# A change to a kernel

A Trainium2 kernel in Tile. Each change is traced through the code before it is run; then its result is given, and at the end why.

## The inputs

The reference program's inputs, by name, type and shape:

~~~text
x: float32 [64, 256, 256]
adj: float32 [64, 256, 256]
L0_gnn_W_ioux: float32 [512, 256]
L0_gnn_b_ioux: float32 [512]
L0_gnn_W_iouh: float32 [512, 256]
L0_gnn_b_iouh: float32 [512]
L0_gnn_W_coux: float32 [256, 256]
L0_gnn_b_coux: float32 [256]
L0_gnn_W_couh: float32 [256, 256]
L0_gnn_b_couh: float32 [256]
L1_gnn_W: float32 [256, 256]
L1_gnn_b: float32 [256]
L2_gnn_Wv: float32 [256, 256]
L2_gnn_bv: float32 [256]
L2_gnn_Wk: float32 [256, 256]
L2_gnn_bk: float32 [256]
L2_gnn_Wq: float32 [256, 256]
L2_gnn_bq: float32 [256]
L2_gnn_Wo: float32 [256, 256]
L2_gnn_bo: float32 [256]
L3_gnn_Wq: float32 [256, 256]
L3_gnn_bq: float32 [256]
L3_gnn_Wk: float32 [256, 256]
L3_gnn_bk: float32 [256]
L3_gnn_Wv: float32 [256, 256]
L3_gnn_bv: float32 [256]
L3_gnn_Wo: float32 [256, 256]
L3_gnn_bo: float32 [256]
~~~

## The kernel

This version passes the check below. Parts that the changes do not touch are left out, as marked.

~~~python
import math
from contextlib import ExitStack
import concourse.bass as bass
import concourse.tile as tile
from concourse import mybir
from concourse.masks import make_identity
from concourse._compat import with_exitstack
F32 = mybir.dt.float32
BF16 = mybir.dt.bfloat16
AF = mybir.ActivationFunctionType
ALU = mybir.AluOpType
AX = mybir.AxisListType
NEG = 9000000000000000.0
EPS = 1e-5
FMAX = 3.0e38
P = 128
def _load_w(nc, pool, w, name):
    t = pool.tile([P, 2, w.shape[1]], F32, name=name)
    nc.scalar.dma_start(t, w.rearrange("(k p) n -> p k n", p=P))
    return t
def _load_row(nc, pool, b, name):
    n = b.shape[0]
    t = pool.tile([P, n], F32, name=name)
    nc.scalar.dma_start(t, b.unsqueeze(0).to_broadcast([P, n]))
    return t
def _load_col(nc, t, b):
    with nc.allow_non_contiguous_dma(reason="bias vector across partitions"):
        nc.scalar.dma_start(t, b.rearrange("(c p) -> p c", p=P))
def _load_wT(nc, tmp, psum, w, ident, dst, name):
    n = w.shape[0] // P
    nat = tmp.tile([P, n, 256], F32, name=f"nat_{name}")
    nc.sync.dma_start(nat, w.rearrange("(c p) d -> p c d", p=P))
    for c in range(n):
        pt = psum.tile([P, 2, P], F32, tag="wt", name=f"wt_{name}_{c}")
        for k in range(2):
            nc.tensor.transpose(pt[:, k, :], nat[:, c, k * P:(k + 1) * P], ident)
        nc.vector.tensor_copy(dst(c), pt)
def _split_bf16(nc, pool, dst, src, name):
    shape = list(src.shape)
    rest = pool.tile(shape, F32, name=f"{name}_rest")
    nc.vector.tensor_copy(rest, src)
    for s in range(3):
        part = pool.tile(shape, BF16, name=f"{name}_{s}")
        nc.vector.tensor_copy(part, rest)
        if s < 2:
            back = pool.tile(shape, F32, name=f"{name}_back{s}")
            nc.vector.tensor_copy(back, part)
            nc.vector.tensor_sub(rest, rest, back)
        nc.sync.dma_start(dst[s:s + 1], part)
def _recurrence(tc, ident, Hd, x, adj, W_ioux, b_ioux, W_iouh, b_iouh, W_coux, b_coux, W_couh, b_couh):
    nc = tc.nc
    B, N, D = x.shape
    T = 32
    NB = N // T
    U = 8
    LAG = U + 1
    W = 2 * T
    GB = 8
    XB = 4
    NG = B // 4
    HB = B // 2
    FAR = (2, 4, 4, 4, 4, 4, 3, 4)
    with ExitStack() as ctx:
        const = ctx.enter_context(tc.tile_pool(name="r_const", bufs=1))
        WxT = const.tile([P, 2, 2, 3, P], F32, name="WxT")
        WhT = const.tile([P, 2, 2, 3, P], F32, name="WhT")
        bias3 = const.tile([3, 2, 3, P], BF16, name="bias3")
        ones3 = const.tile([3, B], BF16, name="ones3")
        tri = const.tile([P, P], F32, name="tri")
        window = [const.tile([P, T], F32, name=f"window{w}") for w in range(2)]
        dinv = const.tile([P, N], F32, name="dinv")
        Hw = const.tile([P, HB, D], F32, name="Hw")
        def ring(lo, hi):
            while lo < hi:
                end = min(hi, (lo // W + 1) * W)
                yield lo, end, lo % W
                lo = end
        with tc.tile_pool(name="r_setup", bufs=1) as tmp, tc.tile_pool(
            name="r_setup_ps", bufs=2, space=bass.MemoryType.PSUM
        ) as tps:
            for WT, wi, wc, s in ((WxT, W_ioux, W_coux, "x"), (WhT, W_iouh, W_couh, "h")):
                _load_wT(nc, tmp, tps, wi, ident, lambda c: WT[:, :, c % 2, c // 2 * 2, :], "i" + s)
                _load_wT(nc, tmp, tps, wc, ident, lambda c: WT[:, :, c, 1, :], "c" + s)
            bx, bh = (tmp.tile([1, 2, 3, P], F32, name=f"bias_{s}") for s in "xh")
            for t, bi, bc in ((bx, b_ioux, b_coux), (bh, b_iouh, b_couh)):
                for g in range(2):
                    nc.scalar.dma_start(
                        t[:, :, 2 * g, :],
                        bi[g * D:(g + 1) * D].rearrange("(c d) -> c d", c=2).unsqueeze(0),
                    )
                nc.scalar.dma_start(t[:, :, 1, :], bc.rearrange("(c d) -> c d", c=2).unsqueeze(0))
            nc.vector.tensor_add(bx, bx, bh)
            _split_bf16(nc, tmp, bias3, bx, "bias")
            span = tmp.tile([W, T // U, U], F32, name="span")
            nc.gpsimd.memset(span, 1.0)
# ... lines 96 to 99 left out
            for w in range(2):
                first = (w * T - W + T // 2) % W
                for lo, hi, at in ring(first, first + W):
                    for g in range(2):
                        nc.sync.dma_start(
                            window[w][g * W + at:g * W + at + hi - lo],
                            span[lo - first:hi - first].rearrange("p a u -> p (a u)"),
                        )
        nc.vector.memset(ones3, 1.0)
        nc.gpsimd.memset(Hw, 0.0)
        nc.gpsimd.memset(tri, 1.0)
# ... lines 111 to 114 left out
        dram = ctx.enter_context(tc.tile_pool(name="r_dram", bufs=2, space=bass.MemoryType.DRAM))
        Us = dram.tile([2, B, N, P], F32, name="Us", bufs=1)
        def x_product(pb, at, A, Xs):
            for jc, (a, xs) in enumerate(zip(A, Xs)):
                nc.tensor.matmul(
                    pb[:, at, :], a, xs, start=(jc == 0), stop=(jc == len(A) - 1)
                )
        def x_out(half, b, ub):
            for c in range(2):
                nc.sync.dma_start(
                    Us[c, b:b + 4, half * P:(half + 1) * P, :].rearrange("b i f -> i b f"),
                    ub[:, :, c * P:(c + 1) * P],
                )
        with tc.tile_pool(name="r_first", bufs=2) as tmp, tc.tile_pool(
            name="r_first_ps", bufs=4, space=bass.MemoryType.PSUM
        ) as tps:
            for g in range(0, B, GB):
                A = tmp.tile([P, 2, GB, P], F32, tag="A", name=f"xA_{g}")
                Xs = tmp.tile([P, 2, GB, D], F32, tag="X", name=f"xX_{g}")
                for jc in range(2):
                    rows = slice(jc * P, (jc + 1) * P)
                    nc.sync.dma_start(A[:, jc], adj[g:g + GB, rows, 0:P].rearrange("b j i -> j b i"))
                    nc.scalar.dma_start(Xs[:, jc], x[g:g + GB, rows, :].rearrange("b j d -> j b d"))
                nc.gpsimd.tensor_mul(
                    A[:, 0], A[:, 0], tri.unsqueeze(1).to_broadcast([P, GB, P])
                )
                for n in range(0, GB, 4):
                    ub = tmp.tile([P, 4, D], F32, tag="ub", name=f"xu_{g}_{n}")
                    for e in range(0, 4, 2):
                        pb = tps.tile([P, 2, D], F32, tag="x", name=f"xp_{g}_{n}_{e}")
                        for q in range(2):
# ... lines 146 to 149 left out
                            )
                        (nc.vector.tensor_copy if e else nc.scalar.copy)(ub[:, e:e + 2, :], pb)
                    x_out(0, g + n, ub)
        blk = ctx.enter_context(tc.tile_pool(name="r_blk", bufs=2))
        stream = ctx.enter_context(tc.tile_pool(name="r_stream", bufs=2))
        work = ctx.enter_context(tc.tile_pool(name="r_work", bufs=2))
        ps = ctx.enter_context(tc.tile_pool(name="r_ps", bufs=1, space=bass.MemoryType.PSUM))
        copies = []
        loads = []
        transfers = {}
        def next_of(queue, n):
            if queue:
                queue.pop(0)(n)
        def copy_later(out, in_, then=None):
            def f(n):
                nc.scalar.copy(out, in_)
                if then:
                    then(n)
            copies.append(f)
        def load_later(out, in_):
            begun = []
            def f(n):
                nc.scalar.dma_start(out, in_)
                begun.append(n)
            loads.append(f)
            return begun
        def at_step(n, f):
            transfers.setdefault(n, []).append(f)
        def base_bank(shape, name):
            return ps.tile(shape, F32, tag="base", name=name, bufs=3)
        def degrees(k):
            R = 4
            HT = T // 2
            deg = work.tile([P, HT], F32, tag="deg", name=f"deg_{k}")
            for r in range(0, HT, R):
                rows = stream.tile([P, R, N], F32, tag="rows", name=f"rows_{k}_{r}", bufs=1)
                for h in range(2):
                    at = k * T + h * HT + r
                    nc.sync.dma_start(rows[h * B:(h + 1) * B], adj[:, at:at + R, :])
                yield
                for e in range(0, R, 2):
# ... lines 191 to 194 left out
            zero = work.tile([P, HT], F32, tag="deg0", name=f"deg0_{k}")
# ... lines 196 to 201 left out
            for h in range(2):
                at = k * T + h * HT
                for c in range(2):
                    nc.sync.dma_start(dinv[c * B:(c + 1) * B, at:at + HT], deg[h * B:(h + 1) * B])
        def sums_in(a):
            sums[a] = ACC = blk.tile([P, U, P], F32, tag="ACC", name=f"ACC_{a}", bufs=4)
            nc.sync.dma_start(
                ACC, Us[:, :, a * U:(a + 1) * U, :].rearrange("c b i f -> (c b) i f")
            )
        def x_side():
            def load(g):
                A = stream.tile([P, XB, P], F32, tag="xA", name=f"xA2_{g}")
                Xs = stream.tile([P, XB, D], F32, tag="xX", name=f"xX2_{g}")
                last = None
                for to, of in ((A, adj[g:g + XB, P:N, P:N]), (Xs, x[g:g + XB, P:N, :])):
                    last = load_later(to, of.rearrange("b j d -> j b d"))
                return A, Xs, last
            def cut(tile, lo, n):
                A, _, last = tile
                while not last:
                    next_of(loads, n)
                nc.gpsimd.tensor_mul(
                    A[:, lo:lo + 2], A[:, lo:lo + 2], tri.unsqueeze(1).to_broadcast([P, 2, P])
                )
# ... lines 226 to 228 left out
            for g in range(0, B, XB):
                A, Xs, last = tiles.pop(0)
                ub = stream.tile([P, 4, D], F32, tag="ub", name=f"xu2_{g}")
# ... lines 232 to 258 left out
        def early_load(got=[]):
            _, k, lo, hi, t = early.pop(0)
            rows = hi - lo
            if t == 0:
                Es[k, lo] = dram.tile([2, NG, 4, T, P], F32, name=f"Es_{k}_{lo}", bufs=1)
            Hs = stream.tile([P, GB, D], F32, tag="Hs", name=f"Hs_{k}_{lo}_{t}", bufs=4)
# ... lines 265 to 267 left out
            if t % 2 == 0:
                A = stream.tile([P, 2 * GB, T], F32, tag="A", name=f"A_{k}_{lo}_{t}")
# ... lines 270 to 273 left out
                got[:] = [A]
            early_in.append((last, k, lo, hi, t, Hs, *got))
        def early_ahead(n):
            if len(early_in) < 4 and early and early[0][0] <= n:
                if early[0][1] * T < P or not x_left:
                    early_load()
        def early_fill(n):
            if early_pb:
                pb, e = early_pb.pop(), 1
            else:
                if not early_in or not all(f and n > f[0] + 1 for f in early_in[0][0]):
                    return False
                _, k, lo, _, t = early_in[0][0:5]
                pb, e = base_bank([P, 2, D], f"early_{k}_{lo}_{t}"), 0
                early_pb.append(pb)
            _, k, lo, hi, t, Hs, A = early_in[0]
            for q in range(4):
                nc.tensor.matmul(
                    pb[q * T:(q + 1) * T, e, :], A[0:hi - lo, t % 2 * GB + e * 4 + q, :],
                    Hs[0:hi - lo, e * 4 + q, :], start=True, stop=True,
                )
            if e:
                early_in.pop(0)
                if t % 2 == 0:
                    early_ub[:] = [stream.tile([P, 4, D], F32, tag="ub", name=f"eu_{k}_{lo}_{t}")]
                ub = early_ub[0]
                def store():
                    for c in range(2):
                        nc.sync.dma_start(
                            Es[k, lo][c, 2 * t - 2:2 * t + 2].rearrange("n q i f -> (q i) n f"),
                            ub[:, :, c * P:(c + 1) * P],
                        )
                copy_later(
                    ub[:, t % 2 * 2:t % 2 * 2 + 2, :], pb,
                    (lambda n: at_step(n + 1, store)) if t % 2 else None,
                )
            return True
        def early_in_part(first):
            k, i = divmod(first, T)
            for (kk, lo), E in Es.items():
                if kk == k:
                    part = blk.tile([P, U, P], F32, tag="early", name=f"early_sb_{first}_{lo}")
                    nc.sync.dma_start(
                        part, E[:, :, :, i:i + U, :].rearrange("c n q i f -> (c n q) i f")
                    )
                    early_parts.append((first, part))
        early_parts = []
        def late_load(k, n=None):
            An = blk.tile([P, HB, U, T // U], F32, tag="An", name=f"An_{k}")
            raw = stream.tile([P, HB, T], F32, tag="raw", name=f"raw_{k}", bufs=1)
            first, last = k * T - W + T // 2, k * T + T // 2
            if first < 0:
                nc.gpsimd.memset(raw, 0.0)
            begun = []
            for lo, hi, at in ring(max(first, 0), last):
                for g in range(2):
                    to = raw[g * W + at:g * W + at + hi - lo]
                    of = adj[g * HB:(g + 1) * HB, lo:hi, k * T:(k + 1) * T].rearrange(
                        "b j i -> j b i"
                    )
                    if n is None:
                        nc.scalar.dma_start(to, of)
                    else:
                        begun.append(load_later(to, of))
            def cut(lo):
                assert all(begun)
                part = raw[:, lo:lo + HB // 4].rearrange("p b (s u) -> p b s u", u=U)
                take = window[k % 2].rearrange("p (s u) -> p s u", u=U).unsqueeze(1)
                nc.gpsimd.tensor_mul(
                    An[:, lo:lo + HB // 4].rearrange("p b u s -> p b s u"), part,
                    take.to_broadcast(list(part.shape)),
                )
            for e in range(4):
                if n is None:
                    cut(e * HB // 4)
                else:
                    at_step(n + 13 + e, lambda e=e: cut(e * HB // 4))
            return An
        def late(first):
            k, i = divmod(first, T)
            An = tables[k]["An"]
            lb = stream.tile([P, NG, D], F32, tag="lb", name=f"lb_{first}", bufs=1)
            Lb = dram.tile([2, NG, 4, U, P], F32, tag="Lb", name=f"Lb_{first}")
            sides[first] = blk.tile([P, U, P], F32, tag="late", name=f"late_sb_{first}", bufs=1)
            def send():
                for c in range(2):
                    nc.sync.dma_start(
                        Lb[c].rearrange("n q u f -> (q u) n f"),
                        lb[i // U::T // U, :, c * P:(c + 1) * P],
                    )
            def receive():
                nc.sync.dma_start(sides[first], Lb.rearrange("c n q u f -> (c n q) u f"))
            def then(n):
                at_step(n, send)
                at_step(n + 1, receive)
            n = yield
            for u in range(0, NG // 2, 2):
                pb = [base_bank([P, 2, D], f"late_{first}_{u}_{g}") for g in range(2)]
                for e in range(2):
                    for q in range(4):
                        for g in range(2):
                            rows = slice(g * W, (g + 1) * W)
                            b = (u + e) * 4 + q
                            nc.tensor.matmul(
                                pb[g][q * T:(q + 1) * T, e, :],
                                An[rows, b].rearrange("p u s -> p (u s)"),
                                Hw[rows, b, :], start=True, stop=True,
                            )
                    if e:
                        for g in range(2):
                            at = g * NG // 2 + u
                            copy_later(
                                lb[:, at:at + 2, :], pb[g],
                                then if g and u + 2 == NG // 2 else None,
                            )
                    n = yield
        def load_S(k):
            S = blk.tile([P, LAG + T, T], F32, tag="S", name=f"S_{k}")
            lag = min(LAG, k * T)
            nc.scalar.dma_start(
                S[0:B, LAG - lag:], adj[:, k * T - lag:(k + 1) * T, k * T:(k + 1) * T]
            )
            if not lag:
                nc.gpsimd.memset(S[:, LAG - 1], 0.0)
            def double():
                nc.sync.dma_start(S[B:, LAG - lag:], S[0:B, LAG - lag:])
            return S, double
        def chain_S(k):
            Sd = blk.tile([P, T], F32, tag="Sd", name=f"Sd_{k}")
            flat = tables[k]["S"].rearrange("p j i -> p (j i)")
            first = (LAG - 1) * T
            nc.vector.tensor_mul(
                Sd, flat[:, first:first + (T - 1) * (T + 1) + 1:T + 1],
                dinv[:, k * T:(k + 1) * T],
            )
            return Sd
        def load_x(a):
            xq = stream.tile([P, U // 2, D], F32, tag="xq", name=f"xq_{a}", bufs=1)
            for h in range(2):
                at = a * U + h * U // 2
                nc.sync.dma_start(xq[h * B:(h + 1) * B], x[:, at:at + U // 2, :])
            return xq
        def flip_x(a, e, xq):
            pt = base_bank([P, 2, 2, P], f"xqT_ps_{a}_{e}")
            for i in range(2):
                for c in range(2):
                    nc.tensor.transpose(
                        pt[:, i, c, :], xq[:, 2 * e + i, c * P:(c + 1) * P], ident
                    )
            t = xqT[a, e] = stream.tile(
                [P, 2, 2, P], F32, tag="xqT", name=f"xqT_{a}_{e}", bufs=4
            )
            copy_later(t, pt)
        def bias_part(G, gates):
            for o in range(2):
                nc.tensor.matmul(
                    G[o * B:(o + 1) * B], ones3, bias3[:, o, gates], start=True, stop=False,
                    skip_group_check=True,
                )
        def x_part(G, n, kc, gates):
            a, u = divmod(n, U)
            h, i = divmod(u, U // 2)
            for o in range(2):
                nc.tensor.matmul(
                    G[o * B:(o + 1) * B], xqT[a, i // 2][:, i % 2, kc, h * B:(h + 1) * B],
                    WxT[:, kc, o, gates], start=False, stop=False, skip_group_check=True,
                )
        def h_part(G, g, hT):
            for kc in range(2):
                for o in range(2):
                    nc.tensor.matmul(
                        G[o * B:(o + 1) * B], hT[:, kc * B:(kc + 1) * B], WhT[:, kc, o, g],
                        start=False, stop=(kc == 1), skip_group_check=True,
                    )
        def flip(src, tag, n):
            pt = ps.tile([P, P], F32, tag="flip", name=f"{tag}_ps_{n}")
            nc.tensor.transpose(pt, src, ident)
            t = new(tag, n)
            nc.scalar.copy(t, pt)
            return t
        def new(tag, n, bufs=2):
            return work.tile([P, P], F32, tag=tag, name=f"{tag}_{n}", bufs=bufs)
        def cell(j, m, count=1):
            a, u = divmod(m, U)
            k, i = divmod(m, T)
            return sums[a][:, u:u + count, :], tables[k]["S"][:, LAG + j - k * T, i:i + count]
        def push(count):
            for _ in range(min(count, len(pushes))):
                m, j = pushes.pop(0)
                acc, s = cell(j, m)
                nc.vector.scalar_tensor_tensor(
                    acc[:, 0, :], keep[:, j % 2, :], s, acc[:, 0, :], ALU.mult, ALU.add
                )
        def flush(lo, hi):
            for lo, hi, at in ring(max(lo, 0), hi):
                for g in range(2):
                    nc.sync.dma_start(
                        Hd[lo:hi, g * HB:(g + 1) * HB, :],
                        Hw[g * W + at:g * W + at + hi - lo],
                    )
        def state(n):
            h = keep[:, n % 2, :]
            nc.vector.tensor_add(h, zcc, keep[:, 2, :])
            hs = new("hs", n, 7)
            nc.scalar.copy(hs, h)
            ring_in.append((n, hs))
            return hs
        def into_ring():
            n, hs = ring_in.pop(0)
            for o in range(2):
                nc.sync.dma_start(Hw[n % W::W, :, o * P:(o + 1) * P], hs[o * B:(o + 1) * B])
        def push_far(j, hs, first, count):
            acc, s = cell(j, first, count)
            tmp = work.tile([P, 4, P], F32, tag="far", name=f"far_{j}_{first}", bufs=1)
            shape = [P, count, P]
            nc.gpsimd.tensor_mul(
                tmp[:, 0:count, :], hs.unsqueeze(1).to_broadcast(shape),
                s.unsqueeze(2).to_broadcast(shape),
            )
            nc.gpsimd.tensor_add(acc, acc, tmp[:, 0:count, :])
        tables = {k: {} for k in range(NB)}
        sums = {}
        sides = {}
        xqT = {}
        pushes = []
        ring_in = []
        for _ in degrees(0):
# ... lines 501 to 503 left out
        tables[0]["Sd"] = chain_S(0)
        tables[0]["An"] = late_load(0)
        for a in range(3):
            sums_in(a)
        xq = {0: load_x(0)}
        for e in range(2):
            flip_x(0, e, xq[0])
            next_of(copies, 0)
        xq[1] = load_x(1)
        rc = ps.tile([P, 2, P], F32, tag="rc", name="rc_0", bufs=2)
        z = ps.tile([P, P], F32, tag="z", name="z_ps_0")
        for G, gates in ((rc, slice(0, 2)), (z, 2)):
            bias_part(G, gates)
            for kc in range(2):
                x_part(G, 0, kc, gates)
        keep = ps.tile([P, 4, P], F32, tag="keep", name="keep")
        xp = new("xp", 0)
        nc.vector.tensor_scalar(xp, sums[0][:, 0, :], dinv[:, 0:1], None, ALU.mult)
        zcc = hs = None
        late_side = background = None
        behind = []
        x_left = x_side()
        next(x_left)
        def fill(side, n):
            try:
                side.send(n)
                return True
            except StopIteration:
                return False
        def fill_early(n):
            nonlocal x_left
            if not early_fill(n):
                for _ in range(2 if p in (6, 7) else 1):
                    if x_left and not fill(x_left, n):
                        x_left = None
        ctx.enter_context(tc.manual_schedule())
        for n in range(N):
            k, i = divmod(n, T)
            p = n % U
            last = n + 1 == N
            xpT = flip(xp, "xpT", n)
            far = []
            if n:
                assert all(j == n - 2 for _, j in pushes)
                hs = state(n - 1)
                end = min((n - 1) // U * U + 2 * U, N)
                to = list(range(n + 1, end))
                near = to[:len(to) - min(FAR[p], len(to) - 1)] if to else []
                far = to[len(near):]
                pushes += [(m, n - 1) for m in near]
                pushes.sort()
                if p == 0:
                    behind = [(n - 1, hs, m, 4) for m in range(end, min(end + U, N), 4)]
                if p > 3:
                    for _ in range(min(2, len(ring_in))):
                        into_ring()
            if p == 0 and U < n + U < N:
                late_side = late(n + U)
                next(late_side)
            r, c = rc[:, 0, :], rc[:, 1, :]
            if p == 0:
                if n + U < N:
                    flip_x(n // U + 1, 0, xq[n // U + 1])
            elif p < 4:
                fill(late_side, n) if late_side else None
            else:
                fill_early(n)
            h_part(r, 0, xpT)
            while pushes and pushes[0][0] == n + 1:
                push(1)
            if not last:
                kk, ii = divmod(n + 1, T)
                ready = new("ready", n)
                nc.gpsimd.tensor_mul(
                    ready, sums[(n + 1) // U][:, (n + 1) % U, :],
                    dinv[:, n + 1:n + 2].to_broadcast([P, P]),
                )
            push(3)
            if far:
                push_far(n - 1, hs, far[0], len(far))
            if behind:
                push_far(*behind.pop(0))
            if p in (3, 4):
                half = slice((p - 3) * U // 2, (p - 2) * U // 2)
                for first, part in early_parts:
                    acc = sums[first // U][:, half]
                    nc.gpsimd.tensor_add(acc, acc, part[:, half])
                if p == 4:
                    early_parts.clear()
            h_part(z, 2, xpT)
            if p < 4:
                for _ in range(2 if p == 0 else 1):
                    fill(late_side, n) if late_side else None
            else:
                fill_early(n)
            nc.scalar.activation(r, r, AF.Sigmoid)
            rx = new("rx", n)
            nc.vector.tensor_mul(rx, r, xp)
            zc = new("zc", n)
            nc.scalar.activation(zc, z, AF.Sigmoid, scale=-1.0)
            nc.scalar.activation(z, z, AF.Sigmoid)
            rT = flip(rx, "rT", n)
            push(1)
            zx = keep[:, 2, :]
            nc.vector.tensor_mul(zx, z, xp)
            if not last:
                rc = ps.tile([P, 2, P], F32, tag="rc", name=f"rc_{n + 1}", bufs=2)
                bias_part(rc, slice(0, 2))
                x_part(rc, n + 1, 0, slice(0, 2))
            h_part(c, 1, rT)
            for _ in range(2 if p == 3 else 1):
                next_of(copies, n)
            if not last:
                Sd = tables[kk]["Sd"][:, ii:ii + 1]
                v = keep[:, 3, :]
                nc.vector.scalar_tensor_tensor(v, zx, Sd, ready, ALU.mult, ALU.add)
                push(4)
                x_part(rc, n + 1, 1, slice(0, 2))
                z = ps.tile([P, P], F32, tag="z", name=f"z_ps_{n + 1}")
                bias_part(z, 2)
                for kc in range(2):
                    x_part(z, n + 1, kc, 2)
            if p == 4 and n + 4 < N:
                flip_x(n // U + 1, 1, xq.pop(n // U + 1))
            nc.scalar.activation(c, c, AF.Tanh)
            zcc = new("zcc", n)
            nc.vector.tensor_mul(zcc, zc, c)
            if not last:
                xp = new("xp", n + 1)
                nc.vector.scalar_tensor_tensor(xp, zcc, Sd, v, ALU.mult, ALU.add)
            next_of(copies, n)
            if p < 4:
                for _ in range(2):
                    next_of(loads, n)
            if p in (5, 6) and n + 8 - p in sides:
                half = slice(0, U // 2) if p == 6 else slice(U // 2, U)
                part = sums[n // U + 1][:, half]
                nc.gpsimd.tensor_add(part, part, sides[n + 8 - p][:, half])
            for f in transfers.pop(n, ()):
                f()
# ... lines 644 to 647 left out
            if p == 5 and n // U + 2 < N // U:
                xq[n // U + 2] = load_x(n // U + 2)
            if i == 20:
                flush(n - 4 - T, n - 4)
# ... lines 652 to 668 left out
def _layers(tc, ident, Hd, x, adj, w1, b1, l2, l3, out):
    nc = tc.nc
    B, N, D = x.shape
    HEADS = 8
    HD = D // HEADS
    G = P // HD
    ISQ = 1.0 / math.sqrt(HD)
    with ExitStack() as ctx:
        const = ctx.enter_context(tc.tile_pool(name="l_const", bufs=1))
        W1T = const.tile([P, 2, D], F32, name="W1T")
        W2 = {n: _load_w(nc, const, l2["W" + n], f"W2{n}") for n in "qkvo"}
        W3 = {n: _load_w(nc, const, l3["W" + n], f"W3{n}") for n in "qkvo"}
        b1_r = _load_row(nc, const, b1, "b1_r")
        b2_r = {n: _load_row(nc, const, l2["b" + n], f"b2{n}_r") for n in "vo"}
        b3_r = _load_row(nc, const, l3["bo"], "b3o_r")
        cols = const.tile([P, 5, 2], F32, name="b_cols")
        for s, b in enumerate((l2["bq"], l2["bk"], l3["bq"], l3["bk"], l3["bv"])):
            _load_col(nc, cols[:, s, :], b)
        mhalf = const.tile([P, 2], F32, name="mhalf")
        nc.gpsimd.memset(mhalf, -0.5)
        with tc.tile_pool(name="l_setup", bufs=1) as tmp, tc.tile_pool(
            name="l_setup_ps", bufs=2, space=bass.MemoryType.PSUM
        ) as tps:
            _load_wT(nc, tmp, tps, w1, ident, lambda c: W1T[:, :, c * P:(c + 1) * P], "w1")
            bv = tmp.tile([P, 2, P], F32, name="bv3")
            nc.vector.tensor_copy(bv, cols[:, 4, :].unsqueeze(2).to_broadcast([P, 2, P]))
            pb = tps.tile([P, D], F32, tag="wt", name="bv3_ps")
            for k in range(2):
                nc.tensor.matmul(pb, bv[:, k, :], W3["o"][:, k, :], start=(k == 0), stop=(k == 1))
            nc.vector.tensor_add(b3_r, b3_r, pb)
        io = ctx.enter_context(tc.tile_pool(name="l_io", bufs=3))
        work = ctx.enter_context(tc.tile_pool(name="l_work", bufs=2))
        small = ctx.enter_context(tc.tile_pool(name="l_small", bufs=8))
        ps = ctx.enter_context(tc.tile_pool(name="l_ps", bufs=2, space=bass.MemoryType.PSUM))
        def norm(y, t):
            mv = small.tile([P, 2, 2], F32, tag="mv", name=f"mv_{t}")
            for c in range(2):
                st = small.tile([P, 6], F32, tag="st", name=f"st_{t}_{c}")
                nc.vector.bn_stats(st, y[:, c, :])
                nc.vector.bn_aggr(mv[:, c, :], st)
            rstd = small.tile([P, 2], F32, tag="rstd", name=f"rstd_{t}")
# ... lines 710 to 716 left out
        def flipped(src, t):
            pt = ps.tile([P, 2, D], F32, tag="tr", name=f"tr_{t}")
            for a in range(2):
                for c in range(2):
                    nc.tensor.transpose(
                        pt[:, a, c * P:(c + 1) * P], src[:, c, a * P:(a + 1) * P], ident
                    )
            return pt
        def flip(src, tag, t, copy, bufs=2):
            dst = work.tile([P, 2, D], F32, tag=tag, name=f"{tag}_{t}", bufs=bufs)
            copy(dst, flipped(src, t))
            return dst
        def product(lhsT, rhs, t):
            pm = ps.tile([P, 2, D], F32, tag="mm", name=f"mm_{t}")
            for c in range(2):
                for k in range(2):
                    nc.tensor.matmul(
                        pm[:, c, :], lhsT[:, k, c * P:(c + 1) * P], rhs[:, k, :],
                        start=(k == 0), stop=(k == 1),
                    )
            return pm
        def rows(b):
            return b.unsqueeze(1).to_broadcast([P, 2, D])
        def softmax_rows(dst, src, neg, c, scale, mx, sums):
            nc.vector.tensor_tensor_reduce(
                out=dst[:, c, :], in0=src[:, c, :], in1=neg[:, c, :], scale=-scale, scalar=FMAX,
                op0=ALU.add, op1=ALU.min, accum_out=mx,
            )
            nc.scalar.activation(
                dst[:, c, :], dst[:, c, :], AF.Exp, bias=mx, scale=-1.0, accum_out=sums
            )
        def layer_1(b, g):
            y = io.tile([P, 2, D], F32, tag="y", name=f"y_{b}", bufs=4)
            nc.sync.dma_start(y, Hd[:, b, :].rearrange("(c p) d -> p c d", p=P))
            xin = io.tile([P, 2, D], F32, tag="xin", name=f"xin_{b}")
            nc.sync.dma_start(xin, x[b].rearrange("(c p) d -> p c d", p=P))
            ad = io.tile([P, 2, N], F32, tag="ad", name=f"ad_{b}", bufs=4)
            nc.sync.dma_start(ad, adj[b].rearrange("(c p) m -> p c m", p=P))
            g["y"], g["ad"] = y, ad
            nc.gpsimd.tensor_add(y, y, xin)
            norm(y, f"0_{b}")
            deg = small.tile([P, 2], F32, tag="deg", name=f"deg_l_{b}")
            nc.vector.tensor_reduce(deg, ad, AX.X, ALU.add)
            some = small.tile([P, 2], F32, tag="some", name=f"some_{b}")
            nc.vector.tensor_scalar(some, deg, 0.0, None, ALU.is_equal)
            dis = small.tile([P, 2], F32, tag="dis", name=f"dis_{b}")
# ... lines 763 to 768 left out
            adT = work.tile([P, 2, N], F32, tag="adT", name=f"adT_{b}")
            for c in range(2):
                nc.scalar.activation(adT[:, c, :], adT_ps[:, c, :], AF.Copy, scale=dis[:, c:c + 1])
            yield
            xT = flip(y, "xT", f"1_{b}", nc.scalar.copy, 3)
            yield
            t_ps = product(xT, W1T, f"t_{b}")
            t = work.tile([P, 2, D], F32, tag="t", name=f"t_{b}")
# ... lines 777 to 779 left out
            r = work.tile([P, 2, D], F32, tag="g", name=f"g_{b}")
# ... lines 781 to 785 left out
        def layer_2(b, g):
            y, ad = g["y"], g["ad"]
            neg = work.tile([P, 2, N], F32, tag="neg2", name=f"neg2_{b}")
            nc.gpsimd.tensor_scalar(neg, ad, -1.0, NEG, ALU.add, ALU.mult)
            neg3 = work.tile([P, 2, N], F32, tag="neg3", name=f"neg3_{b}")
# ... lines 791 to 795 left out
            for s, n in enumerate("qk"):
                pm = product(W2[n], xT, f"2{n}_{b}")
                m = work.tile([P, 2, N], F32, tag=n + "2", name=f"{n}2_{b}")
# ... lines 799 to 803 left out
            sm = work.tile([P, 2, N], F32, tag="sm2", name=f"sm2_{b}")
            nc.vector.tensor_mul(sm, s_ps, ad)
            mx = small.tile([P, 2], F32, tag="mx2", name=f"mx2_{b}")
            sums = small.tile([P, 2], F32, tag="sums2", name=f"sums2_{b}")
# ... lines 808 to 812 left out
            v = work.tile([P, 2, D], F32, tag="v2", name=f"v2_{b}")
# ... lines 814 to 819 left out
            oT = work.tile([P, 2, N], F32, tag="oT2", name=f"oT2_{b}")
# ... lines 821 to 823 left out
            f = work.tile([P, 2, D], F32, tag="f2", name=f"f_{b}")
# ... lines 825 to 831 left out
        def layer_3(b, g):
# ... lines 833 to 836 left out
            for s, n in enumerate("qk"):
                pm = product(W3[n], xT, f"3{n}_{b}")
                m = work.tile([P, 2, N], F32, tag=n + "3", name=f"{n}3_{b}")
# ... lines 840 to 846 left out
            oT = work.tile([P, 2, N], F32, tag="oT3", name=f"oT3_{b}")
            for hc in range(2):
                s_ps = [
                    ps.tile([P, 2, N], F32, tag=f"sc{i}", name=f"s3_{b}_{hc}_{i}", bufs=1)
# ... lines 851 to 860 left out
                if hc == 0:
                    v_ps = product(xT, W3["v"], f"3v_{b}")
                    v = work.tile([P, 2, D], F32, tag="v3", name=f"v3_{b}")
                    nc.vector.tensor_copy(v, v_ps)
                mx = small.tile([P, G, 2], F32, tag="mx3", name=f"mx3_{b}_{hc}")
                sums = small.tile([P, 2, G], F32, tag="sums3", name=f"sums3_{b}_{hc}")
                pT = []
                for i in range(G):
                    sm = work.tile([P, 2, N], F32, tag="sm3", name=f"sm3_{b}_{hc}_{i}", bufs=4)
# ... lines 870 to 881 left out
                rw = work.tile([P, 2, G, HD], F32, tag="rw", name=f"rw_{b}_{hc}")
                nc.gpsimd.tensor_copy(rw, sums.unsqueeze(3).to_broadcast([P, 2, G, HD]))
                r_ps = ps.tile([P, N], F32, tag="tr", name=f"tr_r_{b}_{hc}")
# ... lines 885 to 888 left out
                rT = work.tile([P, N], F32, tag="rT", name=f"rT_{b}_{hc}")
                nc.scalar.copy(rT, r_ps)
                o_ps = ps.tile([P, N], F32, tag="mm", name=f"o3_{b}_{hc}")
# ... lines 892 to 917 left out
def kernel_body(ctx: ExitStack, tc: tile.TileContext, ins, out):
    nc = tc.nc
    x, adj = ins["x"], ins["adj"]
    B, N, D = x.shape
    main = ctx.enter_context(tc.tile_pool(name="main", bufs=1))
    dram = ctx.enter_context(tc.tile_pool(name="dram", bufs=1, space=bass.MemoryType.DRAM))
    ident = main.tile([P, P], F32, name="ident")
    make_identity(nc, ident)
    Hd = dram.tile([N, B, D], F32, name="Hd")
# ... lines 927 to 936 left out
_INS = [
# ... lines 938 to 944 left out
_OUT = ((64, 256, 256), "float32")
def kernel(**inputs):
# ... lines 947 to 953 left out
    for name in _INS:
        a = _np.ascontiguousarray(inputs[name])
        arrays[f"in_{name}_dram"] = a
        ins[name] = nc.dram_tensor(
            f"in_{name}_dram", a.shape, _mybir.dt.from_np(a.dtype), kind="ExternalInput"
        ).ap()
    out = nc.dram_tensor(
# ... lines 961 to 967 left out
~~~

## The check

Each version is built for the chip and then run in the instruction-level simulator with its race detector on. The run must end, and the outputs must be finite and agree with the reference within bounds. A version can fail by a data race, a semaphore race, a deadlock, NaN or inf, wrong values, a read of memory that it has not written, or a refusal by the build. The simulator fills memory that was never written with NaN and refuses most reads of bytes that still belong to an earlier tile. Tile gives a tile its slot at its first write; tiles of one tag take their slots in the order in which the code first writes them, while other ready work may be reordered; a deadlock over slots is found when the kernel is built.

## Change 1, to the kernel above

~~~diff
--- before.py
+++ after.py
@@ -65,7 +65,7 @@
         WxT = const.tile([P, 2, 2, 3, P], F32, name="WxT")
         WhT = const.tile([P, 2, 2, 3, P], F32, name="WhT")
         bias3 = const.tile([3, 2, 3, P], BF16, name="bias3")
-        ones3 = const.tile([3, B], BF16, name="ones3")
+        ones3 = const.tile([3, 2 * B], BF16, name="ones3")
         tri = const.tile([P, P], F32, name="tri")
         window = [const.tile([P, T], F32, name=f"window{w}") for w in range(2)]
         dinv = const.tile([P, N], F32, name="dinv")
@@ -410,8 +410,7 @@
         def load_x(a):
             xq = stream.tile([P, U // 2, D], F32, tag="xq", name=f"xq_{a}", bufs=1)
             for h in range(2):
-                at = a * U + h * U // 2
-                nc.sync.dma_start(xq[h * B:(h + 1) * B], x[:, at:at + U // 2, :])
+                nc.sync.dma_start(xq[h * B:(h + 1) * B], x[:, a * U + h:(a + 1) * U:2, :])
             return xq
         def flip_x(a, e, xq):
             pt = base_bank([P, 2, 2, P], f"xqT_ps_{a}_{e}")
@@ -424,19 +423,43 @@
                 [P, 2, 2, P], F32, tag="xqT", name=f"xqT_{a}_{e}", bufs=4
             )
             copy_later(t, pt)
-        def bias_part(G, gates):
+        def pair(m):
+            bank = ps.tile([P, 2, 2, P], F32, tag="rc", name=f"rc_{m}", bufs=2)
             for o in range(2):
                 nc.tensor.matmul(
-                    G[o * B:(o + 1) * B], ones3, bias3[:, o, gates], start=True, stop=False,
+                    bank[:, 0, o, :], bias3[:, o, 0], ones3, start=(o == 0), stop=False,
                     skip_group_check=True,
                 )
-        def x_part(G, n, kc, gates):
-            a, u = divmod(n, U)
-            h, i = divmod(u, U // 2)
             for o in range(2):
                 nc.tensor.matmul(
-                    G[o * B:(o + 1) * B], xqT[a, i // 2][:, i % 2, kc, h * B:(h + 1) * B],
-                    WxT[:, kc, o, gates], start=False, stop=False, skip_group_check=True,
+                    bank[o * B:(o + 1) * B, 1], ones3[:, 0:B],
+                    bias3[:, o, 1].unsqueeze(1).to_broadcast([3, 2, P]), start=False, stop=False,
+                    skip_group_check=True,
+                )
+            return bank
+        def pair_x_r(bank, m, kc):
+            a, u = divmod(m, U)
+            for o in range(2):
+                nc.tensor.matmul(
+                    bank[:, 0, o, :], WxT[:, kc, o, 0], xqT[a, u // 4][:, u // 2 % 2, kc, :],
+                    start=False, stop=False, skip_group_check=True,
+                )
+        def pair_x_c(bank, m, kc):
+            for e in range(2):
+                x_part(bank[:, 1, e], m + e, kc, 1)
+        def bias_part(G, g):
+            for o in range(2):
+                nc.tensor.matmul(
+                    G[o * B:(o + 1) * B], ones3[:, 0:B], bias3[:, o, g], start=True, stop=False,
+                    skip_group_check=True,
+                )
+        def x_part(G, n, kc, g):
+            a, u = divmod(n, U)
+            for o in range(2):
+                nc.tensor.matmul(
+                    G[o * B:(o + 1) * B],
+                    xqT[a, u // 4][:, u // 2 % 2, kc, u % 2 * B:(u % 2 + 1) * B],
+                    WxT[:, kc, o, g], start=False, stop=False, skip_group_check=True,
                 )
         def h_part(G, g, hT):
             for kc in range(2):
@@ -445,12 +468,14 @@
                         G[o * B:(o + 1) * B], hT[:, kc * B:(kc + 1) * B], WhT[:, kc, o, g],
                         start=False, stop=(kc == 1), skip_group_check=True,
                     )
-        def flip(src, tag, n):
-            pt = ps.tile([P, P], F32, tag="flip", name=f"{tag}_ps_{n}")
-            nc.tensor.transpose(pt, src, ident)
-            t = new(tag, n)
-            nc.scalar.copy(t, pt)
-            return t
+        def r_part(r, xpT):
+            for o in range(2):
+                for kc in range(2):
+                    nc.tensor.matmul(
+                        r[:, o, :], WhT[:, kc, o, 0],
+                        xpT[:, kc * B:(kc + 1) * B], start=False, stop=(kc == 1),
+                        skip_group_check=True,
+                    )
         def new(tag, n, bufs=2):
             return work.tile([P, P], F32, tag=tag, name=f"{tag}_{n}", bufs=bufs)
         def cell(j, m, count=1):
@@ -510,12 +535,14 @@
             flip_x(0, e, xq[0])
             next_of(copies, 0)
         xq[1] = load_x(1)
-        rc = ps.tile([P, 2, P], F32, tag="rc", name="rc_0", bufs=2)
-        z = ps.tile([P, P], F32, tag="z", name="z_ps_0")
-        for G, gates in ((rc, slice(0, 2)), (z, 2)):
-            bias_part(G, gates)
-            for kc in range(2):
-                x_part(G, 0, kc, gates)
+        z = ps.tile([P, P], F32, name="z")
+        rc = pair(0)
+        for kc in range(2):
+            pair_x_r(rc, 0, kc)
+            pair_x_c(rc, 0, kc)
+        bias_part(z, 2)
+        for kc in range(2):
+            x_part(z, 0, kc, 2)
         keep = ps.tile([P, 4, P], F32, tag="keep", name="keep")
         xp = new("xp", 0)
         nc.vector.tensor_scalar(xp, sums[0][:, 0, :], dinv[:, 0:1], None, ALU.mult)
@@ -541,7 +568,11 @@
             k, i = divmod(n, T)
             p = n % U
             last = n + 1 == N
-            xpT = flip(xp, "xpT", n)
+            pt = ps.tile([P, P], F32, tag="flip", name=f"xpT_ps_{n}")
+            nc.tensor.transpose(pt, xp, ident)
+            xpT = new("xpT", n)
+            nc.scalar.copy(xpT, pt)
+            r, c = rc[:, 0, :, n % 2 * B:(n % 2 + 1) * B], rc[:, 1, n % 2]
             far = []
             if n:
                 assert all(j == n - 2 for _, j in pushes)
@@ -560,7 +591,6 @@
             if p == 0 and U < n + U < N:
                 late_side = late(n + U)
                 next(late_side)
-            r, c = rc[:, 0, :], rc[:, 1, :]
             if p == 0:
                 if n + U < N:
                     flip_x(n // U + 1, 0, xq[n // U + 1])
@@ -568,7 +598,7 @@
                 fill(late_side, n) if late_side else None
             else:
                 fill_early(n)
-            h_part(r, 0, xpT)
+            r_part(r, xpT)
             while pushes and pushes[0][0] == n + 1:
                 push(1)
             if not last:
@@ -591,47 +621,52 @@
                 if p == 4:
                     early_parts.clear()
             h_part(z, 2, xpT)
+            m = n // 2 * 2 + 2
+            if m < N:
+                if n < m - 1:
+                    rc_next = pair(m)
+                pair_x_c(rc_next, m, n % 2)
+            nc.scalar.activation(r, r, AF.Sigmoid)
+            rT = new("rT", n)
+            nc.vector.tensor_mul(
+                rT.rearrange("p (o b) -> p o b", o=2), r, xpT.rearrange("p (o b) -> p o b", o=2)
+            )
+            zc = new("zc", n)
+            nc.scalar.activation(zc, z, AF.Sigmoid, scale=-1.0)
+            nc.scalar.activation(z, z, AF.Sigmoid)
+            push(1)
+            zx = keep[:, 2, :]
+            nc.vector.tensor_mul(zx, z, xp)
+            h_part(c, 1, rT)
+            for _ in range(2 if p == 3 else 1):
+                next_of(copies, n)
             if p < 4:
                 for _ in range(2 if p == 0 else 1):
                     fill(late_side, n) if late_side else None
             else:
                 fill_early(n)
-            nc.scalar.activation(r, r, AF.Sigmoid)
-            rx = new("rx", n)
-            nc.vector.tensor_mul(rx, r, xp)
-            zc = new("zc", n)
-            nc.scalar.activation(zc, z, AF.Sigmoid, scale=-1.0)
-            nc.scalar.activation(z, z, AF.Sigmoid)
-            rT = flip(rx, "rT", n)
-            push(1)
-            zx = keep[:, 2, :]
-            nc.vector.tensor_mul(zx, z, xp)
-            if not last:
-                rc = ps.tile([P, 2, P], F32, tag="rc", name=f"rc_{n + 1}", bufs=2)
-                bias_part(rc, slice(0, 2))
-                x_part(rc, n + 1, 0, slice(0, 2))
-            h_part(c, 1, rT)
-            for _ in range(2 if p == 3 else 1):
-                next_of(copies, n)
             if not last:
                 Sd = tables[kk]["Sd"][:, ii:ii + 1]
                 v = keep[:, 3, :]
                 nc.vector.scalar_tensor_tensor(v, zx, Sd, ready, ALU.mult, ALU.add)
                 push(4)
-                x_part(rc, n + 1, 1, slice(0, 2))
-                z = ps.tile([P, P], F32, tag="z", name=f"z_ps_{n + 1}")
                 bias_part(z, 2)
                 for kc in range(2):
                     x_part(z, n + 1, kc, 2)
+            if m < N:
+                pair_x_r(rc_next, m, n % 2)
             if p == 4 and n + 4 < N:
                 flip_x(n // U + 1, 1, xq.pop(n // U + 1))
             nc.scalar.activation(c, c, AF.Tanh)
             zcc = new("zcc", n)
             nc.vector.tensor_mul(zcc, zc, c)
             if not last:
+                if n % 2:
+                    rc = rc_next
                 xp = new("xp", n + 1)
                 nc.vector.scalar_tensor_tensor(xp, zcc, Sd, v, ALU.mult, ALU.add)
-            next_of(copies, n)
+            for _ in range(2 if p == 3 else 1):
+                next_of(copies, n)
             if p < 4:
                 for _ in range(2):
                     next_of(loads, n)
~~~

### Trace

1. Hunks, with B=64, P=128, D=256, U=8, T=32.
- `ones3` grows to [3,128] bf16.
- `load_x`: half h of `xq` now holds steps a*8+h, +2, +4, +6, so row j of half h is step 2j+h.
- `pair(m)`: a PSUM tile [P,2,2,P] fp32, tag "rc", bufs=2, for steps m and m+1. `[:,0]` holds r transposed, `[:,1]` holds c. `pair_x_r`, `pair_x_c` are new; `bias_part` and `x_part` take one gate and new indices.
- `flip` is removed; `r_part` is added.
- Prologue: `z` is one untagged PSUM tile, never reallocated; `rc = pair(0)`.
- Loop: the xpT transpose is inlined; r and c become views by n%2; `h_part(r)` becomes `r_part`.
- `pair(m)` and `pair_x_c` follow `h_part(z)`; `rT` is a direct VectorE product; the second fill moves after `h_part(c)`; `pair_x_r` comes late in the step; `rc = rc_next` on odd n; p==3 drains two more copies.

2. PSUM space. rc: 2*2*128*4 = 2048 bytes, one bank, times 2. z 1, keep 1, flip 1, base 3. The total is 8 banks, unchanged.

3. Written-bits in `pair`. The Trainium skill, "PSUM — Partial Sum Buffer", states that a first matmul clears the bits of the whole bank on the quadrants it writes, and later ones overwrite where clear and add where set. The o=0 matmul has lhsT `bias3[:,0,0]` [3,128], so it writes 128 partitions and clears all four quadrants. o=1 writes columns 128..255 with bits clear: overwrite. The c bias writes partitions 0..63 or 64..127, columns 256..511, clear: overwrite. All later x and h matmuls carry `start=False` and add. No second start reaches the bank: `pair(m)` takes the other slot. The rhs broadcast [3,2,128] has a zero step on a later dim and 256 output columns, inside one bank. The Trainium skill does not say whether a zero-step moving operand is refused; this stays a small open risk.

4. Layouts. `xqT[a,e][:, i, kc, :]` is the transpose of `xq[:,2e+i]`: columns (h,b), step 8a+2(2e+i)+h. For u: e=u//4, i=u//2%2, h=u%2. u=5 gives e=1, i=0, j=2, h=1, step 5. u=7 gives j=3, h=1, step 7. `pair_x_r` with even m takes both halves: output [feature of chunk o, (parity,b)], which matches `rc[:,0,:,n%2*B:...]`. `r_part` yields [128,64] per o from `WhT[:,kc,o,0]` and `xpT[:,kc*B:(kc+1)*B]`. xpT is [feature,(chunk,b)], so `r*xpT` viewed (o,b) equals the old transpose of `rx`. It has one PSUM input and one SBUF input, which is legal.

5. Both kc for each pair. Even n: m=n+2, `n < m-1` holds, pair built, kc=0. Odd n: m=n+1, no new pair, kc=1, then `rc = rc_next`. n=254 and 255 give m=256, skipped; pair(254) was finished at n=253. Slots: rc_2 is first written in step 0 in slot two. rc_4 is written in step 2 and needs rc_0's slot, whose last reader is `tensor_mul(zcc, zc, c)` of step 1, traced earlier. No cycle forms.

6. `z` reused. `bias_part(z,2)` with start=True follows `tensor_mul(zx, z, xp)` on the same tile, so Tile orders the write after the read. The next `h_part(z)` adds onto set bits.

7. Is each xqT tile written before its first read? The prologue copies xqT[0,0] and [0,1] at once. xqT[a,1] (m=8a+4) is first read at p=2 of block a; xqT[a+1,0] (m=8a+8) first at p=6 by `pair_x_c`, before that step's `next_of(copies)`. The writes are deferred through `copy_later`, so the queue is counted. `late`: NG=16, u in 0,2,4,6, eight sends do work, two copies at each e=1.
- p=0 (n≥8... condition `U < n+U < N`): flip_x queues X0; two fills do u0e0, u0e1 after the first drain, which pops X0. Queue L,L; the end drain pops one; 1 left.
- p=1: first fill u2e0; drain pops L; second fill u2e1 adds 2; end pops 1; 1 left.
- p=2: the same with u4; 1 left.
- p=3: u6e0; the drain of 2 pops 1; u6e1 adds 2; the new end drain of 2 pops both. The queue is empty, with `then(n)` called at p=3, before `transfers.pop(n)` of that step, so `send` runs at p=3 and `receive` at p=4, ahead of the read of `sides` at p=5. This explains the added drain.
- X0 is written at p=0 of block a, read at p=6: ordered. X1 is queued at p=4 after both fills. `early_fill` adds one copy per two calls, so at most one per step; mid drain at p=4, end drain, then two per step. X1 is popped by p=5 or so and read ten steps minus four later, at p=2 of block a+1. The x_side copies are in lines left out; p=6,7 fill twice, but p=0..3 drain nine against nine queued for n≥8, so a backlog from x_side would delay `then` past p=3.

8. Backlog test. If `then` ran at a mid drain of p=4, `send` would fall at p=4 and `receive` at p=5, after `tensor_add(part, part, sides[...])` in trace order, since transfers pop after it: a read of unwritten `sides`. Drain slots p=0..3: 2+2+2+4=10, against X0 plus 8. The p=3 mid drain had one spare, so a backlog of one entering p=0 shifts: p0 pops old, X0, 2 left; p1 pops 2, adds 2; p2 the same; p3 mid pops 2, adds 2, end pops 2. A backlog of one is absorbed; two is not. The old code drained 9 with a tolerance of zero at p=3, so the new count is no tighter. In p=4..7 the second fill now follows the mid drain, so copies from p=7's second fill have only the end drain; x_side's lines are left out and the backlog cannot be formed.

9. Base slots, bufs=3. At p=0 X0's bank is copied before the late pair takes two banks. At p=1 the first fill allocates two banks for u2 while one L copy from u0 is still queued: one held, two free (X0's and the first L's). Total three, fits. The same holds at p=2 and p=3. With a backlog of one, both u0 copies would be pending at p=1's first fill, needing four banks; the scalar copies are traced later than matmuls that `activation(r)` waits behind on TensorE order, a deadlock. In the old code p=0 did both fills, then popped X0 and one L, so it also tolerated no backlog; the new order at p=0 is no worse.

10. xqT slots, bufs=4. X0 of a+1 at p=0 replaces xqT[a-1,0], and X1 at p=4 replaces xqT[a-1,1], last read at p=6 of a-1 by `x_part(z, n+1)`. Free.

11. Bank sharing of r and c. Tile serialises two engines on one tile's bank; all matmuls into the rc banks have K=128 or K=3 from partition 0, one row group start. The removed `flip` took only its own waits.

12. No certain fault appears. The riskiest accesses are the `start=False` c bias, closed by `start=(o == 0)` over 128 partitions, and the copy backlog from x_side after the moved fill. A pass is forecast, with a deadlock or a builder refusal the lesser chances.

Verdict before the run: it passes the check (chance of passing: 66 in 100).

### Result

The version passed the check. It also gave the right result on a Trainium2 chip.

## Why change 1 passed

A near version read memory that it had not written, or went out of bounds:

~~~text
RuntimeError: Attempt to read data for sbuf tensor late_sb_16_1166 (id: 165) accessed memory that's potentially conflicting with
  - xX_56_452 (line 133, id: 58)
~~~

From that version to this one (the hunks that bear on the fault; 7 others are left out):

~~~diff
--- before.py
+++ after.py
@@ -651,8 +662,10 @@
             nc.vector.tensor_mul(zcc, zc, c)
             if not last:
-                c = c_next
+                if n % 2:
+                    rc = rc_next
                 xp = new("xp", n + 1)
                 nc.vector.scalar_tensor_tensor(xp, zcc, Sd, v, ALU.mult, ALU.add)
-            next_of(copies, n)
+            for _ in range(2 if p == 3 else 1):
+                next_of(copies, n)
             if p < 4:
                 for _ in range(2):
~~~

The weakest place is the deferred `copies` queue that feeds `sides`. The rule comes from the code: `transfers.pop(n, ())` is traced after `tensor_add(part, part, sides[n + 8 - p][:, half])`, which first reads at p=5. So `receive` must run by p=4, and `then` must be called by p=3.

The change moves the second `fill(late_side, n)` behind the mid-step drain. With an empty queue at p=0, one copy is left after each of p=0, 1 and 2. At p=3 the mid drain pops it, then the fill queues two more, the last carrying `then`. The added `for _ in range(2 if p == 3 else 1): next_of(copies, n)` pops both: `send` at p=3, `receive` at p=4. The original kernel needed one pop there, as both fills preceded the mid drain.

The near version had a single `next_of(copies, n)` at the end of the step. `then` slipped to p=4 and `receive` to p=5, behind the add. The message names `late_sb_16_1166`, the first late tile, whose bytes still belonged to `xX_56_452`. The reader is likely that add at n=13, where `n + 8 - p` is 16.

The trace in hindsight. Steps 7 and 8 decided it: the queue count explains the added drain, and step 8 describes the near version's failure.

Three counts are false. Step 1 says p==3 drains two more copies; the end drain goes from one pop to two, so it drains one more. Step 7 says p=0..3 drain nine; the changed code has 2+2+2+4 = 10 pops against nine queued, as step 8 counts. Step 7 says X1 is popped by p=5 and read "ten steps minus four later"; from p=5 to p=2 of the next block is five steps. Step 7's claim that a backlog "would delay `then` past p=3" was corrected in step 8 for a backlog of one.

The backlog bounds in steps 7 to 9 rested on left-out `x_side` lines; step 9's deadlock case is not run. The build and the chip run settle the zero-step rhs of step 3, the `start=False` c bias, and that no harmful backlog arises at these shapes.

To carry over. When a change moves a call that queues deferred copies past a drain of that queue, recount pushes and pops step by step, and check that the callback which loads a tile is still traced before that tile's first read.
